# A change to a kernel

A Trainium2 kernel in raw Bass. Each change is traced through the code before it is run; then its result is given, and at the end why.

## The inputs

From the reference program:

~~~python
kernel_name = 'mk_prb_d1_jaxref_r8_15db8b'
_drawn_inputs = setup_inputs
def setup_inputs(seed: int=0):
    np.random.seed(seed)
    _w = jnp.asarray
    def _L0_attn_setup():
        import jax, jax.numpy as jnp
        import numpy as np
        B, S, D, H = (4, 256, 128, 16)
        DK = D // H
        def apply_rope(x, pos, inv_freq):
            sincos = pos[:, :, None].astype(jnp.float32) * inv_freq
            sin = jnp.repeat(jnp.sin(sincos), 2, axis=-1)[:, None]
            cos = jnp.repeat(jnp.cos(sincos), 2, axis=-1)[:, None]
            x_rot = jnp.stack([-x[..., 1::2], x[..., ::2]], axis=-1).reshape(x.shape)
            return x * cos + x_rot * sin
        key = jax.random.key(seed)
        ks = jax.random.split(key, 5)
        scale = 1.0 / np.sqrt(D)
        x = jax.random.normal(ks[0], (B, S, D), dtype=jnp.float32)
        W_q = jax.random.normal(ks[1], (D, D), dtype=jnp.float32) * scale
        W_k = jax.random.normal(ks[2], (D, D), dtype=jnp.float32) * scale
        W_v = jax.random.normal(ks[3], (D, D), dtype=jnp.float32) * scale
        W_o = jax.random.normal(ks[4], (D, D), dtype=jnp.float32) * scale
        return {'x': x, 'W_q': W_q, 'W_k': W_k, 'W_v': W_v, 'W_o': W_o}
    _L0_attn_in = _L0_attn_setup()
    def _L0_ffn_setup():
        import jax, jax.numpy as jnp
        import numpy as np
        E, K, D, F = (8, 2, 128, 512)
        EPS = 1e-06
        B, S = (2, 128)
        key = jax.random.key(seed)
        ks = jax.random.split(key, 6)
        s_in = 1.0 / np.sqrt(D)
        s_mid = 1.0 / np.sqrt(F)
        return {'x': jax.random.normal(ks[0], (B, S, D), dtype=jnp.float32), 'Wg': jax.random.normal(ks[1], (D, E), dtype=jnp.float32) * s_in, 'gamma': jnp.ones((E, D), dtype=jnp.float32), 'beta': jnp.zeros((E, D), dtype=jnp.float32), 'W1': jax.random.normal(ks[2], (E, D, F), dtype=jnp.float32) * s_in, 'b1': jnp.zeros((E, F), dtype=jnp.float32), 'W2': jax.random.normal(ks[3], (E, F, D), dtype=jnp.float32) * s_mid, 'b2': jnp.zeros((E, D), dtype=jnp.float32)}
    _L0_ffn_in = _L0_ffn_setup()
    _d = {'L0_attn_x': _L0_attn_in['x'], 'L0_attn_W_q': _L0_attn_in['W_q'], 'L0_attn_W_k': _L0_attn_in['W_k'], 'L0_attn_W_v': _L0_attn_in['W_v'], 'L0_attn_W_o': _L0_attn_in['W_o'], 'L0_ffn_Wg': _L0_ffn_in['Wg'], 'L0_ffn_gamma': _L0_ffn_in['gamma'], 'L0_ffn_beta': _L0_ffn_in['beta'], 'L0_ffn_W1': _L0_ffn_in['W1'], 'L0_ffn_b1': _L0_ffn_in['b1'], 'L0_ffn_W2': _L0_ffn_in['W2'], 'L0_ffn_b2': _L0_ffn_in['b2']}
    _x0 = _d['L0_attn_x']
    _d['L0_attn_x'] = jax.random.normal(jax.random.fold_in(jax.random.key(seed), 1), (4, 1024, 128), dtype=_x0.dtype)
    del _x0
    return _d
def setup_inputs(seed=0):
    import zlib
    import numpy as np
    out = dict(_drawn_inputs(seed))
    spreads = {'L0_ffn_gamma': (1.0, 0.2),
     'L0_ffn_beta': (0.0, 0.316),
     'L0_ffn_b1': (0.0, 0.319),
     'L0_ffn_b2': (0.0, 0.1)}
    factors = {}
    for name, (base, spread) in spreads.items():
        noise = np.random.default_rng([zlib.crc32(name.encode()), seed]).standard_normal(out[name].shape)
        drawn = base * np.exp(spread * noise) if base else spread * noise
        out[name] = jnp.asarray(drawn.astype(out[name].dtype))
    for name, factor in factors.items():
        out[name] = (out[name] * factor).astype(out[name].dtype)
    return out
~~~

## The kernel

This version passes the check below. Parts that the changes do not touch are left out, as marked.

~~~python
import math
from contextlib import ExitStack
import numpy as np
import concourse.bass as bass
from concourse import mybir
F32 = mybir.dt.float32
F32R = mybir.dt.float32r
I32 = mybir.dt.int32
U32 = mybir.dt.uint32
ALU = mybir.AluOpType
ACT = mybir.ActivationFunctionType
AX = mybir.AxisListType
P = 128
B, S, D = 4, 1024, 128
H, DK = 16, 8
E, F = 8, 512
T = B * S // P
TB = S // P
CH = 512
KB = S // P
FC = F // P
VW = DK + 1
QUADS = H // 4 * B
PER_QUAD = 2 * KB
PER_BATCH = 4 * PER_QUAD
STEPS = B * PER_BATCH
UNITS = 4
COPIES = 4
HIGH_BITS = -4096
ROPE_ORDER = ((0, 0), (0, 1), (1, 1), (1, 0))
SLOT_TILES = 72
ZERO_TILES = 18
W_LEN = F + F + FC + 2 + D
W2_AT, B1_AT, GA_AT, BE_AT, B2_AT = F, 2 * F, 2 * F + FC, 2 * F + FC + 1, 2 * F + FC + 2
LATE_E = 4
SCALE = 1.0 / math.sqrt(DK)
SAFE = 60.0
WO_AT, COLUMNS_AT = 3, 5
TURN_AT = {8 + 2 * k: (1 + k // 2, k % 2) for k in range(2 * (B - 1))}
VALUES_AT = {11 + k: (1 + k // 4, k % 4) for k in range(4 * (B - 1))}
TOP_AT = {4: 0, 15: 1, 19: 2, 23: 3}
ROUTE_AT, RANKS_AT, PLACE_AT, SLOTS_AT = 24, 25, 27, 28
RESIDUAL_AT = {47 + k: k for k in range(8)}
ROPE_AT = {PER_BATCH * b + 36 + 2 * r: (b + 1, r) for b in range(B - 1) for r in range(4)}
SPLIT_AT = {n + 1: piece for n, piece in ROPE_AT.items()}
BOUND_AT = {PER_BATCH * b + 44: b + 1 for b in range(B - 1)}
FLAG_AT = {PER_BATCH * b + 46: b + 1 for b in range(B - 1)}
PROJECT_AT = {PER_BATCH * (b + 1) + 3 + 2 * h: (b, h) for b in range(B - 1) for h in range(2)}
PROJECT_AT[STEPS - 4] = (B - 1, 0)
FFN_FROM = 68
KEPT = set(ROPE_AT) | set(FLAG_AT) | set(PROJECT_AT)
FFN_STEPS = [n for n in range(FFN_FROM, STEPS) if n not in KEPT][:2 * SLOT_TILES]
FFN_ONE = {n: k // 2 for k, n in enumerate(FFN_STEPS) if k % 2 == 0}
FFN_TWO = {n: k // 2 for k, n in enumerate(FFN_STEPS) if k % 2 == 1}
MERGE_AT = {STEPS - 12 + 4 * b: b for b in range(B - 1)}
def bank_uses():
    count, use = [0, 0], {}
    def take(k, *piece):
        count[k] += 1
        use[piece] = count[k]
    take(0, "turn", 0, 0)
    take(1, "turn", 0, 1)
    take(0, "bound", 0)
    for n in range(STEPS):
        if n == WO_AT:
            take(0, "wo")
        if n == COLUMNS_AT:
            take(1, "rows")
        if n in TURN_AT:
            take(0, "turn", *TURN_AT[n])
        if n in VALUES_AT:
            take(1, "values", *VALUES_AT[n])
        if n == RANKS_AT:
            take(1, "ranks")
        if n in ROPE_AT:
            take(0, "plain", *ROPE_AT[n])
            take(1, "rotated", *ROPE_AT[n])
        if n in FLAG_AT:
            take(0, "bound", FLAG_AT[n])
        if n in PROJECT_AT:
            take(0, "out", *PROJECT_AT[n])
        if n == FFN_FROM - 1:
            take(1, "tile", 0)
        if n in FFN_ONE:
            take(0, "one", FFN_ONE[n])
            if FFN_ONE[n] + 1 < SLOT_TILES:
                take(1, "tile", FFN_ONE[n] + 1)
        if n in FFN_TWO:
            take(1, "two", FFN_TWO[n])
    take(0, "out", B - 1, 1)
    return use
USE = bank_uses()
def build(nc, x_d, wq_d, wk_d, wv_d, wo_d, wg_d, gamma_d, beta_d, w1_d, b1_d, w2_d, b2_d, cos_d, sin_d, const_d,
          out_d):
    ctx = ExitStack()
    with ctx:
        def sb(name, shape, dt=F32):
            return ctx.enter_context(nc.sbuf_tensor(name, shape, dt))
        def sem(name):
            return ctx.enter_context(nc.semaphore(name))
        xs_d = nc.dram_tensor("slot_in", [SLOT_TILES * P, D], F32, kind="Internal").ap()
        ys_d = nc.dram_tensor("slot_out", [SLOT_TILES * P, D], F32, kind="Internal").ap()
# ... lines 103 to 107 left out
        hl = sb("hl", [P, 2, 2, S])
# ... lines 109 to 120 left out
        rank = work[:, 6 * T * E:8 * T * E].rearrange("p (a t e) -> p a t e", a=2, e=E)
        turned = [sb(f"turned{k}", [P, CH]) for k in range(2)]
        rotated = sb("rotated", [P, CH])
        cos, sin = sb("cos", [P, S]), sb("sin", [P, S])
        const = sb("const", [P, 4 * P])
        ident, before = const[:, 0:P], const[:, P:2 * P]
        head_of = const[:, 2 * P:2 * P + H]
        iota_e, iota_t = const[:, 3 * P:3 * P + E], const[:, 3 * P + E:3 * P + E + SLOT_TILES + 2]
        wr = sb("wr", [P, 4, D])
        wT = sb("wT", [P, 4, D])
        rows = sb("rows", [P, D])
        ones = sb("ones", [P, P])
        wvg = sb("wvg", [P, D + E])
# ... lines 134 to 138 left out
        oT = sb("oT", [P, 2 * CH])
# ... lines 140 to 146 left out
        exp_s = sb("exp_s", [P, 4, E])
        exp_i = sb("exp_i", [P, 2, E], I32)
        slot_f = sb("slot_f", [P, 2, T])
        slot = sb("slot", [P, 2, T], U32)
        owner_f = sb("owner_f", [1, 2, SLOT_TILES + 2])
        owner = sb("owner", [1, SLOT_TILES + 2], I32)
        biggest = sb("biggest", [P, 3])
        flag_f = sb("flag_f", [1, B])
        flag = sb("flag", [1, B], I32)
        shift = sb("shift", [P, S])
        mx = sb("mx", [P, 4 * TB])
        mrow = sb("mrow", [4 * TB, 3, P])
        sc = [ctx.enter_context(nc.psum_tensor(f"sc{k}", [P, 2 * CH], F32)) for k in range(2)]
        acc = [ctx.enter_context(nc.psum_tensor(f"acc{k}", [P, CH], F32)) for k in range(2)]
        bank = [ctx.enter_context(nc.psum_tensor(f"bank{k}", [P, CH], F32)) for k in range(2)]
        x_in = [sem(f"x_in{b}") for b in range(B)]
        const_in, wqk_in, wv_in, wo_in, gate_in, rope_in, rows_in, exp_in = (
            sem(n) for n in ("const_in", "wqk_in", "wv_in", "wo_in", "gate_in", "rope_in", "rows_in", "exp_in"))
# ... lines 165 to 167 left out
        v_one, shift_zero, xs_zero, zeroed = (sem(n) for n in ("v_one", "shift_zero", "xs_zero", "zeroed"))
        wqk_tr, wv_tr, wT_ok, wvg_ok, wo_sorted = (sem(n) for n in ("wqk_tr", "wv_tr", "wT_ok", "wvg_ok", "wo_sorted"))
        proj, rope_out, high_ok, low_ok = (sem(n) for n in ("proj", "rope_out", "high_ok", "low_ok"))
        v_mm, v_act, v_ok = (sem(n) for n in ("v_mm", "v_act", "v_ok"))
        bank_full = [sem(f"bank_full{k}") for k in range(2)]
        bank_taken = [sem(f"bank_taken{k}") for k in range(2)]
        bound_ok, flag_ok, table_in = sem("bound_ok"), sem("flag_ok"), sem("table_in")
        first_in = sem("first_in")
        stack_in = [sem(f"stack_in{k}") for k in range(2)]
        s_mm, e_ok, pv_mm, acc_out, oT_ok = (sem(n) for n in ("s_mm", "e_ok", "pv_mm", "acc_out", "oT_ok"))
        gap_ok, gate_exp, pick_ok, slot_ok, owner_ok = (sem(n) for n in ("gap_ok", "gate_exp", "pick_ok", "slot_ok",
                                                                         "owner_ok"))
        scattered, base_ok, w_ok, merged, out_ok = (sem(n) for n in ("scattered", "base_ok", "w_ok", "merged",
# ... lines 181 to 186 left out
        block = ctx.enter_context(nc.Block())
        def wait(eng, s, value):
            if value > 0:
                eng.wait_ge(s, value)
        def body_steps(b):
            return range(PER_BATCH * b - 1, PER_BATCH * (b + 1) - 1)
        @block.sync
        def _(sp):
# ... lines 195 to 201 left out
            def load_stack(q, cols, landed):
                g = q % 4
                for s in range(2):
                    for c in range(COPIES):
                        part = c // 2 if s == 0 else c % 2
                        sp.dma_start(stack[q % 2][s][c:P:COPIES, cols], hl[32 * g:32 * g + 32, s, part, cols]
                                     ).then_inc(landed, 16)
            sp.wait_ge(low_ok, 2)
            load_stack(0, slice(0, CH), first_in)
            sp.wait_ge(low_ok, 4)
            load_stack(0, slice(CH, S), stack_in[0])
            load_stack(1, slice(0, S), stack_in[1])
# ... lines 214 to 221 left out
            def load_pair(m):
                if m >= 2:
                    sp.wait_ge(bank_taken[1], USE["tile", 2 * (m - 2) + 1])
                sp.dma_start(xt[m % 2], xs_d[2 * m * P:(2 * m + 2) * P, :].rearrange("(u p) d -> p u d", p=P)
                             ).then_inc(xt_in[m % 2], 16)
            def store_pair(m):
                sp.wait_ge(bank_taken[1], USE["two", 2 * m + 1])
                sp.dma_start(ys_d[2 * m * P:(2 * m + 2) * P, :].rearrange("(u p) d -> p u d", p=P),
                             ys[m % 2]).then_inc(y_out[m % 2], 16)
            def store_max(q):
                b = q // 4
                sp.wait_ge(m_split[b], q % 4 + 1)
                for j in range(4):
                    for i in range(2):
                        sp.dma_start(shift[32 * j + i:32 * j + i + 1, :].rearrange("o (q c) -> o q c", c=P),
                                     mrow[TB * j:TB * (j + 1), 1 + i, :]).then_inc(m_in[b], 16)
# ... lines 238 to 316 left out
        def _(pe):
            def enter_bank(k, *piece):
                wait(pe, bank_taken[k], USE[piece] - 1)
            pe.wait_ge(const_in, 16)
            pe.wait_ge(wqk_in, 32)
            for k in range(2):
                last = nc.tensor.transpose(acc[0][:, k * D:(k + 1) * D], wr[:, k, :], ident)
            last.then_inc(wqk_tr, 1)
            pe.wait_ge(wv_in, 16)
            nc.tensor.transpose(acc[1][:, 0:D], wr[:, 2, :], ident).then_inc(wv_tr, 1)
            def turn(b, h):
                if b == 0:
                    pe.wait_ge((xn_dve, xn_act)[h], 4)
                else:
                    pe.wait_ge(xn_pool, TB * (b - 1) + 4 * (h + 1))
                k = h if b == 0 else 0
                enter_bank(k, "turn", b, h)
                for u in range(4):
                    last = nc.tensor.transpose(bank[k][:, u * P:(u + 1) * P], xn[:, TB * b + 4 * h + u, :], ident)
                last.then_inc(bank_full[k], 1)
            def xnT_is_there(b, h):
                pe.wait_ge(bank_taken[1 if (b, h) == (0, 1) else 0], USE["turn", b, h])
            def values_of(dst, b, m):
                for u in range(2):
                    t = TB * b + 2 * m + u
                    last = nc.tensor.matmul(dst[:, u * (D + E):(u + 1) * (D + E)], xnT[:, t * P:(t + 1) * P],
                                            wvg[:, :], start=True, stop=True)
                return last
            def values(b, m):
                xnT_is_there(b, m // 2)
                enter_bank(1, "values", b, m)
                values_of(bank[1], b, m).then_inc(bank_full[1], 1)
            def project_qk(dst, b, c, k):
                return nc.tensor.matmul(dst, wT[:, k, :], xnT[:, b * S + c * CH:b * S + (c + 1) * CH], start=True,
                                        stop=True)
            def rope(b, r):
                c, s = ROPE_ORDER[r]
                enter_bank(0, "plain", b, r)
                project_qk(bank[0][:, :], b, c, 2 * s).then_inc(bank_full[0], 1)
                enter_bank(1, "rotated", b, r)
                project_qk(bank[1][:, :], b, c, 2 * s + 1).then_inc(bank_full[1], 1)
            def check_bound(b):
                pe.wait_ge(bound_ok, b + 1)
                enter_bank(0, "bound", b)
                nc.tensor.matmul(bank[0][0:1, 0:H], biggest[:, 2:3], head_of, start=True, stop=True
                                 ).then_inc(bank_full[0], 1)
            turn(0, 0)
            turn(0, 1)
            pe.wait_ge(wT_ok, 6)
            for r in range(4):
                c, s = ROPE_ORDER[r]
                xnT_is_there(0, c)
                wait(pe, rope_out, r - 1)
                for k in range(2):
                    last = project_qk(sc[r % 2][:, k * CH:(k + 1) * CH], 0, c, 2 * s + k)
                last.then_inc(proj, 1)
            pe.wait_ge(wvg_ok, 1)
            pe.wait_ge(gate_in, 16)
            for m in range(4):
                wait(pe, v_act, 2 * (m - 1))
                values_of(acc[m % 2], 0, m).then_inc(v_mm, 1)
            check_bound(0)
            pe.wait_ge(rope_out, 4)
            def scores(n, u, slow):
                q, kb, half = n // PER_QUAD, n % KB, n // KB % 2
                qs, ks = stack[q % 2]
                at = slice(half * CH, (half + 1) * CH)
                for i in range(2):
                    r = 32 * (2 * u + i)
                    dst = sc[u][:, i * CH:(i + 1) * CH]
                    last = nc.tensor.matmul(dst, ks[r:r + 32, kb * P:(kb + 1) * P].bitcast(F32R),
                                            qs[r:r + 32, at].bitcast(F32R), start=True, stop=not slow)
                    if slow:
                        last = nc.tensor.matmul(dst, ones[r:r + 32, :].bitcast(F32R),
                                                shift[r:r + 32, at].bitcast(F32R), start=False, stop=True)
                last.then_inc(s_mm, 1)
            def maxima(q):
                b, base = q // 4, q % 4
                qs, ks = stack[q % 2]
                wait(pe, e_ok, 2 * PER_QUAD * q)
                pe.wait_ge(shift_zero, 1)
                pe.wait_ge(ones_ok, 1)
                for n in range(4 * TB):
                    j, t = n // TB, n % TB
                    wait(pe, m_red[b], 4 * TB * base + n - 1)
                    for half in range(2):
                        last = nc.tensor.matmul(sc[n % 2][:, half * CH:(half + 1) * CH],
# ... lines 404 to 407 left out
                pe.wait_ge(m_red[b], 4 * TB * (base + 1))
                nc.tensor.transpose(sc[0][0:4 * TB, 0:P], mx[:, :], ident).then_inc(m_tr[b], 1)
                pe.wait_ge(m_in[b], 16 * 8 * (base + 1))
            def weigh(n):
                qh, kb = n // KB, n % KB
                b, g = qh // 8, qh // 2 % 4
                if kb == 0:
                    wait(pe, acc_out, qh - 1)
                pe.wait_ge(e_ok, 2 * n + 2)
                for j in range(4):
# ... lines 418 to 421 left out
            def turn_wo():
                pe.wait_ge(wo_sorted, 1)
                enter_bank(0, "wo")
                nc.tensor.transpose(bank[0][:, 0:D], wo_by_head[:, :], ident).then_inc(bank_full[0], 1)
            def turn_rows():
                pe.wait_ge(rows_in, 48)
                enter_bank(1, "rows")
                nc.tensor.transpose(bank[1][:, 0:48], rows[0:48, :], ident[0:48, 0:48]).then_inc(bank_full[1], 1)
            def ranks():
                pe.wait_ge(pick_ok, 1)
                enter_bank(1, "ranks")
                nc.tensor.matmul(bank[1][:, 0:T * E], before, cnt[:, 0, :, :], start=True, stop=True)
                nc.tensor.matmul(bank[1][:, T * E:2 * T * E], ones[:, :], cnt[:, 0, :, :], start=True, stop=True
                                 ).then_inc(bank_full[1], 1)
            def tile_in(t):
                pe.wait_ge(xt_in[t // 2 % 2], 16 * (t // 4 + 1))
                enter_bank(1, "tile", t)
                nc.tensor.transpose(bank[1][:, 0:P], xt[t // 2 % 2][:, t % 2, :], ident).then_inc(bank_full[1], 1)
            def layer_one(t):
                pe.wait_ge(w_ok, t + 1)
                pe.wait_ge(bank_taken[1], USE["tile", t])
                enter_bank(0, "one", t)
                for c in range(FC):
                    last = nc.tensor.matmul(bank[0][:, c * P:(c + 1) * P], w_tile[t % 3][:, c * P:(c + 1) * P],
                                            xsT[t % 2], start=True, stop=True)
                last.then_inc(bank_full[0], 1)
            def layer_two(t):
                pe.wait_ge(bank_taken[0], USE["one", t])
                enter_bank(1, "two", t)
                for c in range(FC):
                    last = nc.tensor.matmul(bank[1][:, 0:D], hT[t % 2][:, c, :],
                                            w_tile[t % 3][:, W2_AT + c * D:W2_AT + (c + 1) * D],
                                            start=(c == 0), stop=(c == FC - 1))
                last.then_inc(bank_full[1], 1)
            def project_out(b, h):
                pe.wait_ge(oT_ok, 2 * b + h + 1)
                enter_bank(0, "out", b, h)
                for i in range(4):
                    last = nc.tensor.matmul(bank[0][:, i * D:(i + 1) * D],
                                            oT[:, h * CH + i * P:h * CH + (i + 1) * P], woT[:, :], start=True,
                                            stop=True)
                last.then_inc(bank_full[0], 1)
            def aside(n):
                if n == WO_AT:
# ... lines 466 to 470 left out
                if n in VALUES_AT:
                    values(*VALUES_AT[n])
                if n == RANKS_AT:
                    ranks()
                if n in ROPE_AT:
                    rope(*ROPE_AT[n])
                if n in FLAG_AT:
                    check_bound(FLAG_AT[n])
                if n in PROJECT_AT:
                    project_out(*PROJECT_AT[n])
                if n == FFN_FROM - 1:
                    tile_in(0)
                if n in FFN_ONE:
                    layer_one(FFN_ONE[n])
                    if FFN_ONE[n] + 1 < SLOT_TILES:
                        tile_in(FFN_ONE[n] + 1)
                if n in FFN_TWO:
                    layer_two(FFN_TWO[n])
            def attend(b, slow):
                for n in body_steps(b):
                    q = (n + 1) // PER_QUAD
                    if n + 1 == 0:
                        pe.wait_ge(first_in, 16 * 2 * COPIES)
                        if slow:
                            pe.wait_ge(stack_in[0], 16 * 2 * COPIES)
                    elif n + 1 == 4:
                        pe.wait_ge(stack_in[0], 16 * 2 * COPIES)
                    elif (n + 1) % PER_QUAD == 0:
                        pe.wait_ge(stack_in[q % 2], 16 * 2 * COPIES * (q // 2 + 1))
                    if slow and (n + 1) % PER_QUAD == 0:
                        maxima(q)
                    for u in range(2):
                        wait(pe, e_ok, 2 * n + u + 1)
                        scores(n + 1, u, slow)
                    if n == 0:
                        pe.wait_ge(v_act, 8)
                        pe.wait_ge(v_one, 1)
                        pe.wait_ge(acc_clear, 2)
                    if n >= 0:
                        if n % PER_BATCH == 0 and n > 0:
                            pe.wait_ge(v_ok, 4 * (n // PER_BATCH))
                        weigh(n)
                        aside(n)
            for b in range(B):
                pe.wait_ge(flag_ok, b + 1)
                fast = pe.value_load(flag[0:1, b:b + 1], min_val=0, max_val=1)
                with pe.If(fast == 1):
# ... lines 518 to 523 left out
        def _(act):
            act.dma_start(const[:, :], const_d).then_inc(const_in, 16)
            for k, w in enumerate((wq_d, wk_d)):
                act.dma_start(wr[:, k, :], w).then_inc(wqk_in, 16)
            act.dma_start(cos[:, :], cos_d).then_inc(rope_in, 16)
            act.dma_start(sin[:, :], sin_d).then_inc(rope_in, 16)
            act.wait_ge(const_in, 16)
            nc.scalar.activation(small[:, 1, 0:1], ident[:, 0:1], ACT.Exp).then_inc(table_in, 1)
            act.wait_ge(wqk_tr, 1)
            ps = acc[0][:, 0:2 * D].rearrange("p (k d) -> p k d", k=2)
            for s in range(2):
                nc.scalar.copy(wT[:, 2 * s, :], ps[:, s, :]).then_inc(wT_ok, 1)
                two = ps[:, s, :].rearrange("p (i r) -> p i r", r=2)
                rot = wT[:, 2 * s + 1, :].rearrange("p (i r) -> p i r", r=2)
                nc.scalar.mul(rot[:, :, 0], two[:, :, 1], -1.0).then_inc(wT_ok, 1)
                nc.scalar.copy(rot[:, :, 1], two[:, :, 0]).then_inc(wT_ok, 1)
            act.wait_ge(wv_tr, 1)
            nc.scalar.copy(wvg[:, 0:D], acc[1][:, 0:D]).then_inc(wvg_ok, 1)
            act.wait_ge(ln_ok, 1)
            for t in range(4, TB):
                nc.scalar.activation(xn[:, t, :], x[:, t, :], ACT.Identity, scale=small[:, 6, t:t + 1],
                                     bias=small[:, 8, t:t + 1]).then_inc(xn_act, 1)
            act.wait_ge(bank_full[1], USE["turn", 0, 1])
            nc.scalar.copy(xnT[:, CH:2 * CH], bank[1][:, :]).then_inc(bank_taken[1], 1)
            for m in range(4):
                act.wait_ge(v_mm, m + 1)
                src = acc[m % 2][:, 0:2 * (D + E)].rearrange("p (t c) -> p t c", t=2)
                nc.scalar.copy(v9[:, 0, 2 * m:2 * m + 2, :, 0:DK],
                               src[:, :, 0:D].rearrange("p t (h d) -> p t h d", h=H)).then_inc(v_act, 1)
                nc.scalar.copy(score[:, 2 * m:2 * m + 2, :], src[:, :, D:D + E]).then_inc(v_act, 1)
            act.wait_ge(table_in, 1)
            for n in range(STEPS):
                for u in range(2):
                    act.wait_ge(s_mm, 2 * n + u + 1)
                    nc.scalar.activation(ring[:, (2 * n + u) % UNITS, :, :],
                                         sc[u][:, :].rearrange("p (h c) -> p h c", h=2),
                                         ACT.Exp, scale=SCALE).then_inc(e_ok, 1)
                if n == RANKS_AT:
                    act.wait_ge(gap_ok, 1)
                    nc.scalar.activation(small[:, 1, :], small[:, 0, :], ACT.Exp).then_inc(gate_exp, 1)
        @block.vector
        def _(v):
            chain = [0]
            def link(ins):
                chain[0] += 1
                ins.then_inc(dve, 1)
                v.wait_ge(dve, chain[0])
            def bank_is_full(k, *piece):
                v.wait_ge(bank_full[k], USE[piece])
            nc.vector.memset(ones[:, :], 1.0).then_inc(ones_ok, 1)
            def rsqrt(src, dst, ts):
                val, tmp, half = small[:, src, ts], small[:, 10, ts], small[:, 12, ts]
                y = small[:, dst, ts]
                nc.vector.tensor_scalar(half, val, -0.5, None, ALU.mult)
                link(nc.vector.tensor_scalar(tmp.bitcast(I32), val.bitcast(I32), 1, None, ALU.arith_shift_right))
                link(nc.vector.tensor_scalar(y.bitcast(I32), tmp.bitcast(I32), -1.0, float(0x5f3759df), ALU.mult,
                                             ALU.add))
                for _ in range(3):
                    link(nc.vector.tensor_tensor(tmp, y, y, ALU.mult))
                    link(nc.vector.tensor_tensor(tmp, tmp, half, ALU.mult))
                    link(nc.vector.scalar_tensor_tensor(out=y, in0=tmp, scalar=1.5, in1=y, op0=ALU.add, op1=ALU.mult))
            def moments(b):
                v.wait_ge(x_in[b], 16)
                for t in range(TB * b, TB * (b + 1)):
                    last = nc.vector.bn_stats(stats[:, t, :], x[:, t, :])
                link(last)
                for t in range(TB * b, TB * (b + 1)):
                    last = nc.vector.bn_aggr(mv[:, t, :], stats[:, t, :])
                link(last)
            def factors(ts):
                link(nc.vector.tensor_scalar(small[:, 9, ts], mv[:, ts, 1], 1e-5, None, ALU.add))
                rsqrt(9, 6, ts)
                nc.vector.scalar_tensor_tensor(out=small[:, 8, ts], in0=mv[:, ts, 0], scalar=-1.0,
                                               in1=small[:, 6, ts], op0=ALU.mult, op1=ALU.mult).then_inc(ln_ok, 1)
            def split_high(r):
                c, s = ROPE_ORDER[r]
                at = slice(c * CH, (c + 1) * CH)
                return nc.vector.tensor_scalar(hl[:, s, 0, at].bitcast(I32), turned[r % 2][:, :].bitcast(I32),
                                               HIGH_BITS, None, ALU.bitwise_and)
            def bound(b):
                for s in range(2):
                    last = nc.vector.tensor_reduce(biggest[:, s:s + 1], hl[:, s, 0, :], AX.X, ALU.max,
                                                   apply_absolute_value=True)
                link(last)
                nc.vector.tensor_tensor(biggest[:, 2:3], biggest[:, 0:1], biggest[:, 1:2], ALU.mult
                                        ).then_inc(bound_ok, 1)
            def decide(b):
                bank_is_full(0, "bound", b)
                nc.vector.reduce_max(flag_f[:, b:b + 1], bank[0][0:1, 0:H], AX.X).then_inc(bank_taken[0], 1)
                v.wait_ge(bank_taken[0], USE["bound", b])
                nc.vector.tensor_scalar(flag[:, b:b + 1], flag_f[:, b:b + 1], 0.998 * SAFE / SCALE, None, ALU.is_le
                                        ).then_inc(flag_ok, 1)
            moments(0)
            factors(slice(0, TB))
            v.wait_ge(ln_ok, 1)
            for t in range(4):
                nc.vector.tensor_scalar(xn[:, t, :], x[:, t, :], small[:, 6, t:t + 1], small[:, 8, t:t + 1],
                                        ALU.mult, ALU.add).then_inc(xn_dve, 1)
            bank_is_full(0, "turn", 0, 0)
            nc.vector.tensor_copy(xnT[:, 0:CH], bank[0][:, :]).then_inc(bank_taken[0], 1)
            v.wait_ge(rope_in, 32)
            for r in range(4):
                c, s = ROPE_ORDER[r]
                at = slice(c * CH, (c + 1) * CH)
                v.wait_ge(proj, r + 1)
                wait(v, low_ok, r - 1)
                nc.vector.tensor_tensor(turned[r % 2][:, :], sc[r % 2][:, 0:CH], cos[:, at], ALU.mult)
                nc.vector.tensor_tensor(rotated[:, :], sc[r % 2][:, CH:2 * CH], sin[:, at], ALU.mult
                                        ).then_inc(rope_out, 1)
                v.wait_ge(rope_out, r + 1)
                link(nc.vector.tensor_tensor(turned[r % 2][:, :], turned[r % 2][:, :], rotated[:, :], ALU.add))
                split_high(r).then_inc(high_ok, 1)
            v.wait_ge(high_ok, 4)
            bound(0)
            decide(0)
            v.wait_ge(v_act, 8)
            for k in range(2):
                nc.vector.memset(acc[k][:, :], 0.0).then_inc(acc_clear, 1)
            for b in range(1, B):
                moments(b)
# ... lines 644 to 651 left out
            def maxima(q):
                b, base = q // 4, q % 4
                for n in range(4 * TB):
                    v.wait_ge(m_mm[b], 4 * TB * base + n + 1)
                    nc.vector.reduce_max(mx[:, n:n + 1], sc[n % 2][:, :], AX.X).then_inc(m_red[b], 1)
                v.wait_ge(m_tr[b], base + 1)
                wait(v, m_in[b], 16 * 8 * base)
                nc.vector.tensor_scalar(mrow[:, 0, :], sc[0][0:4 * TB, 0:P], -1.0, None, ALU.mult
                                        ).then_inc(m_chain[b], 1)
# ... lines 661 to 678 left out
            def take_wo():
                bank_is_full(0, "wo")
                nc.vector.tensor_copy(woT[:, :], bank[0][:, 0:D]).then_inc(bank_taken[0], 1)
            def take_rows():
                bank_is_full(1, "rows")
                nc.vector.tensor_copy(w_all[:, :, B1_AT:B1_AT + FC],
                                      bank[1][:, 0:32].rearrange("p (e c) -> p e c", e=E))
                nc.vector.tensor_copy(w_all[:, :, GA_AT], bank[1][:, 32:40])
                nc.vector.tensor_copy(w_all[:, :, BE_AT], bank[1][:, 40:48]).then_inc(bank_taken[1], 1)
            def take_turned(b, h):
                bank_is_full(0, "turn", b, h)
                at = b * S + h * CH
                nc.vector.tensor_copy(xnT[:, at:at + CH], bank[0][:, :]).then_inc(bank_taken[0], 1)
            def take_values(b, m):
                t = TB * b + 2 * m
                bank_is_full(1, "values", b, m)
                src = bank[1][:, 0:2 * (D + E)].rearrange("p (t c) -> p t c", t=2)
                nc.vector.tensor_copy(v9[:, b, 2 * m:2 * m + 2, :, 0:DK],
                                      src[:, :, 0:D].rearrange("p t (h d) -> p t h d", h=H)).then_inc(v_ok, 1)
                nc.vector.tensor_copy(score[:, t:t + 2, :], src[:, :, D:D + E]).then_inc(bank_taken[1], 1)
            def tops(b):
                if b > 0:
                    v.wait_ge(bank_taken[1], USE["values", b, 3])
                for t in range(TB * b, TB * (b + 1)):
                    last = nc.vector.max(top[:, t, :], score[:, t, :])
                link(last)
                for t in range(TB * b, TB * (b + 1)):
                    last = nc.vector.max_index(topi[:, t, :], top[:, t, :], score[:, t, :])
                link(last)
# ... lines 708 to 716 left out
            def take_ranks():
                bank_is_full(1, "ranks")
                nc.vector.tensor_copy(rank[:, :, :, :], bank[1][:, :].rearrange("p (a t e) -> p a t e", a=2, e=E)
                                      ).then_inc(bank_taken[1], 1)
            def gates():
                v.wait_ge(gate_exp, 1)
                e, w1, w2, ws = small[:, 1, :], small[:, 2, :], small[:, 3, :], small[:, 4, :]
                link(nc.vector.tensor_scalar(w2, e, 1.0, None, ALU.add))
                link(nc.vector.reciprocal(w1, w2))
                link(nc.vector.tensor_tensor(w2, e, w1, ALU.mult))
                link(nc.vector.tensor_tensor(ws, w1, w2, ALU.add))
                link(nc.vector.tensor_tensor(ws, ws, small[:, 11, :], ALU.mult))
# ... lines 729 to 770 left out
            def residuals(k):
                v.wait_ge(xh_ok, 4 * k + 4)
                for t in range(4 * k, 4 * k + 4):
                    nc.vector.scalar_tensor_tensor(out=x[:, t, :], in0=xn[:, t, :], scalar=small[:, 4, t:t + 1],
                                                   in1=x[:, t, :], op0=ALU.mult, op1=ALU.add).then_inc(base_ok, 1)
            def take_rope(b, r):
                c = ROPE_ORDER[r][0]
                at = slice(c * CH, (c + 1) * CH)
                bank_is_full(0, "plain", b, r)
                nc.vector.tensor_tensor(turned[r % 2][:, :], bank[0][:, :], cos[:, at], ALU.mult
                                        ).then_inc(bank_taken[0], 1)
                bank_is_full(1, "rotated", b, r)
                nc.vector.tensor_tensor(rotated[:, :], bank[1][:, :], sin[:, at], ALU.mult
                                        ).then_inc(bank_taken[1], 1)
            def split(b, r):
                c, s = ROPE_ORDER[r]
                at = slice(c * CH, (c + 1) * CH)
                v.wait_ge(bank_taken[0], USE["plain", b, r])
                v.wait_ge(bank_taken[1], USE["rotated", b, r])
                link(nc.vector.tensor_tensor(turned[r % 2][:, :], turned[r % 2][:, :], rotated[:, :], ALU.add))
                for k in range(2):
                    v.wait_ge(stack_in[k], 16 * 2 * COPIES * 2 * b)
                link(split_high(r))
                nc.vector.tensor_tensor(hl[:, s, 1, at], turned[r % 2][:, :], hl[:, s, 0, at], ALU.subtract
                                        ).then_inc(low_ok, 1)
            def add_out(b, h):
                t = TB * b + 4 * h
                bank_is_full(0, "out", b, h)
                nc.vector.tensor_tensor(x[:, t:t + 4, :], bank[0][:, :].rearrange("p (t d) -> p t d", t=4),
                                        x[:, t:t + 4, :], ALU.add).then_inc(bank_taken[0], 1)
            def weights(t):
                e = v.value_load(owner[0:1, t:t + 1], min_val=0, max_val=E - 1)
                nc.vector.tensor_copy(w_tile[t % 3], w_all[:, bass.ds(e, 1), :].rearrange("p o w -> p (o w)")
                                      ).then_inc(w_ok, 1)
            def columns(t):
                bank_is_full(1, "tile", t)
                v.wait_ge(w_ok, t + 1)
                nc.vector.tensor_scalar(xsT[t % 2], bank[1][:, 0:P], w_tile[t % 3][:, GA_AT:GA_AT + 1],
                                        w_tile[t % 3][:, BE_AT:BE_AT + 1], ALU.mult, ALU.add
                                        ).then_inc(bank_taken[1], 1)
            def relu(t):
                bank_is_full(0, "one", t)
                for c in range(FC):
                    last = nc.vector.tensor_scalar(hT[t % 2][:, c, :], bank[0][:, c * P:(c + 1) * P],
                                                   w_tile[t % 3][:, B1_AT + c:B1_AT + c + 1], 0.0, ALU.add, ALU.max)
                last.then_inc(bank_taken[0], 1)
            def rows_out(t):
                bank_is_full(1, "two", t)
                if t % 2 == 0:
                    wait(v, y_out[t // 2 % 2], 16 * (t // 4))
                nc.vector.tensor_tensor(ys[t // 2 % 2][:, t % 2, :], bank[1][:, 0:D],
                                        w_tile[t % 3][:, B2_AT:B2_AT + D], ALU.add).then_inc(bank_taken[1], 1)
            def merge(b):
                v.wait_ge(gathered[b], 16 * 2 * TB)
                for src, wk in ((xn, 2), (second, 3)):
                    for t in range(TB * b, TB * (b + 1)):
                        last = nc.vector.scalar_tensor_tensor(out=x[:, t, :], in0=src[:, t, :],
                                                              scalar=small[:, wk, t:t + 1], in1=x[:, t, :],
                                                              op0=ALU.mult, op1=ALU.add)
                    if wk == 2:
                        link(last)
                last.then_inc(merged, 1)
            def aside(n):
# ... lines 834 to 853 left out
                if n in RESIDUAL_AT:
                    residuals(RESIDUAL_AT[n])
                if n in ROPE_AT:
                    take_rope(*ROPE_AT[n])
                if n in SPLIT_AT:
                    split(*SPLIT_AT[n])
                if n in BOUND_AT:
                    v.wait_ge(low_ok, 4 * (BOUND_AT[n] + 1))
                    bound(BOUND_AT[n])
                if n in FLAG_AT:
                    decide(FLAG_AT[n])
                if n in PROJECT_AT:
                    add_out(*PROJECT_AT[n])
                if n == FFN_FROM - 1:
                    v.wait_ge(scattered, 16 * 2 * T)
                    v.wait_ge(base_ok, T)
                    v.wait_ge(exp_in, 16 * 3 * E)
                    v.wait_ge(owner_ok, 1)
                    weights(0)
                    columns(0)
                    weights(1)
                if n in FFN_ONE:
                    t = FFN_ONE[n]
                    relu(t)
                    if t + 1 < SLOT_TILES:
                        columns(t + 1)
                    if t + 2 < SLOT_TILES:
                        weights(t + 2)
                if n in FFN_TWO:
                    rows_out(FFN_TWO[n])
                if n in MERGE_AT:
                    merge(MERGE_AT[n])
            for b in range(B):
                v.wait_ge(flag_ok, b + 1)
                fast = v.value_load(flag[0:1, b:b + 1], min_val=0, max_val=1)
                for n in body_steps(b):
# ... lines 890 to 898 left out
def positions():
    return np.arange(S).reshape(P, TB).T.reshape(S)
def rope_tables():
    inv_freq = (np.float32(1.0) / np.power(np.float32(10000.0), np.arange(0, DK, 2, dtype=np.float32)
                                           / np.float32(DK))).astype(np.float32)
    angle = positions().astype(np.float32)[None, :] * np.tile(np.repeat(inv_freq, 2), H)[:, None]
    return np.cos(angle).astype(np.float32), np.sin(angle).astype(np.float32)
def constants():
    c = np.zeros((P, 4 * P), np.float32)
    i = np.arange(P)
    c[:, 0:P] = np.eye(P)
    c[:, P:2 * P] = i[:, None] < i[None, :]
    c[:, 2 * P:2 * P + H] = (i[:, None] // DK) == np.arange(H)[None, :]
    c[:, 3 * P:3 * P + E] = np.arange(E)
    c[:, 3 * P + E:3 * P + E + SLOT_TILES + 2] = np.arange(SLOT_TILES + 2)
    return c
INPUTS = ["L0_attn_x", "L0_attn_W_q", "L0_attn_W_k", "L0_attn_W_v", "L0_attn_W_o", "L0_ffn_Wg", "L0_ffn_gamma",
          "L0_ffn_beta", "L0_ffn_W1", "L0_ffn_b1", "L0_ffn_W2", "L0_ffn_b2"]
def kernel(**inputs):
# ... lines 918 to 921 left out
    cos, sin = rope_tables()
    given = [(n, np.ascontiguousarray(inputs[n])) for n in INPUTS]
    given += [("rope_cos", cos), ("rope_sin", sin), ("shape_constants", constants())]
    for name, a in given:
        arrays[name] = a
        args.append(nc.dram_tensor(name, a.shape, mybir.dt.from_np(a.dtype), kind="ExternalInput").ap())
    args.append(nc.dram_tensor("out", (B, S, D), F32, kind="ExternalOutput").ap())
# ... lines 929 to 931 left out
~~~

## The check

Each version is built for the chip and then run in the instruction-level simulator with its race detector on. The run must end, and the outputs must be finite and agree with the reference within bounds. A version can fail by a data race, a semaphore race, a deadlock, NaN or inf, wrong values, a read of memory that it has not written, or a refusal by the build. The simulator fills memory that was never written with NaN and refuses most reads of bytes that still belong to an earlier tile.

## Change 1, to the kernel above

~~~diff
--- before.py
+++ after.py
@@ -5,6 +5,7 @@
 from concourse import mybir
 F32 = mybir.dt.float32
 F32R = mybir.dt.float32r
+BF16 = mybir.dt.bfloat16
 I32 = mybir.dt.int32
 U32 = mybir.dt.uint32
 ALU = mybir.AluOpType
@@ -43,7 +44,7 @@
 RESIDUAL_AT = {47 + k: k for k in range(8)}
 ROPE_AT = {PER_BATCH * b + 36 + 2 * r: (b + 1, r) for b in range(B - 1) for r in range(4)}
 SPLIT_AT = {n + 1: piece for n, piece in ROPE_AT.items()}
-BOUND_AT = {PER_BATCH * b + 44: b + 1 for b in range(B - 1)}
+NORM_AT = {n + 3: piece for n, piece in ROPE_AT.items()}
 FLAG_AT = {PER_BATCH * b + 46: b + 1 for b in range(B - 1)}
 PROJECT_AT = {PER_BATCH * (b + 1) + 3 + 2 * h: (b, h) for b in range(B - 1) for h in range(2)}
 PROJECT_AT[STEPS - 4] = (B - 1, 0)
@@ -60,6 +61,7 @@
         use[piece] = count[k]
     take(0, "turn", 0, 0)
     take(1, "turn", 0, 1)
+    take(0, "norm", 0)
     take(0, "bound", 0)
     for n in range(STEPS):
         if n == WO_AT:
@@ -75,18 +77,20 @@
         if n in ROPE_AT:
             take(0, "plain", *ROPE_AT[n])
             take(1, "rotated", *ROPE_AT[n])
+        if n in NORM_AT:
+            take(0, "norm", *NORM_AT[n])
         if n in FLAG_AT:
             take(0, "bound", FLAG_AT[n])
         if n in PROJECT_AT:
             take(0, "out", *PROJECT_AT[n])
         if n == FFN_FROM - 1:
             take(1, "tile", 0)
+        if n in FFN_TWO:
+            take(1, "two", FFN_TWO[n])
         if n in FFN_ONE:
             take(0, "one", FFN_ONE[n])
             if FFN_ONE[n] + 1 < SLOT_TILES:
                 take(1, "tile", FFN_ONE[n] + 1)
-        if n in FFN_TWO:
-            take(1, "two", FFN_TWO[n])
     take(0, "out", B - 1, 1)
     return use
 USE = bank_uses()
@@ -124,7 +128,7 @@
         cos, sin = sb("cos", [P, S]), sb("sin", [P, S])
         const = sb("const", [P, 4 * P])
         ident, before = const[:, 0:P], const[:, P:2 * P]
-        head_of = const[:, 2 * P:2 * P + H]
+        head_row = const[:, 2 * P:2 * P + 2 * H]
         iota_e, iota_t = const[:, 3 * P:3 * P + E], const[:, 3 * P + E:3 * P + E + SLOT_TILES + 2]
         wr = sb("wr", [P, 4, D])
         wT = sb("wT", [P, 4, D])
@@ -150,7 +154,10 @@
         slot = sb("slot", [P, 2, T], U32)
         owner_f = sb("owner_f", [1, 2, SLOT_TILES + 2])
         owner = sb("owner", [1, SLOT_TILES + 2], I32)
-        biggest = sb("biggest", [P, 3])
+        head_of = sb("head_of", [P, 2 * H], BF16)
+        square = oT[:, :].bitcast(BF16).rearrange("p (r c) -> p r c", r=4)
+        norms = sb("norms", [P, 1])
+        norm_b = sb("norm_b", [1, 3, H])
         flag_f = sb("flag_f", [1, B])
         flag = sb("flag", [1, B], I32)
         shift = sb("shift", [P, S])
@@ -171,7 +178,8 @@
         v_mm, v_act, v_ok = (sem(n) for n in ("v_mm", "v_act", "v_ok"))
         bank_full = [sem(f"bank_full{k}") for k in range(2)]
         bank_taken = [sem(f"bank_taken{k}") for k in range(2)]
-        bound_ok, flag_ok, table_in = sem("bound_ok"), sem("flag_ok"), sem("table_in")
+        sum_ok, sq_ok, flag_ok, table_in, head_ok = (
+            sem(n) for n in ("sum_ok", "sq_ok", "flag_ok", "table_in", "head_ok"))
         first_in = sem("first_in")
         stack_in = [sem(f"stack_in{k}") for k in range(2)]
         s_mm, e_ok, pv_mm, acc_out, oT_ok = (sem(n) for n in ("s_mm", "e_ok", "pv_mm", "acc_out", "oT_ok"))
@@ -355,11 +363,14 @@
                 project_qk(bank[0][:, :], b, c, 2 * s).then_inc(bank_full[0], 1)
                 enter_bank(1, "rotated", b, r)
                 project_qk(bank[1][:, :], b, c, 2 * s + 1).then_inc(bank_full[1], 1)
+            def head_norm(b, r):
+                c, s = ROPE_ORDER[r]
+                j = 32 * (2 * s + c)
+                pe.wait_ge(sq_ok, 4 * b + r + 1)
+                return nc.tensor.matmul(bank[0][j:j + 32, :], head_of[:, :], square[:, r, :], start=True, stop=True)
             def check_bound(b):
-                pe.wait_ge(bound_ok, b + 1)
                 enter_bank(0, "bound", b)
-                nc.tensor.matmul(bank[0][0:1, 0:H], biggest[:, 2:3], head_of, start=True, stop=True
-                                 ).then_inc(bank_full[0], 1)
+                nc.tensor.transpose(bank[0][0:1, 0:P], norms[:, :], ident).then_inc(bank_full[0], 1)
             turn(0, 0)
             turn(0, 1)
             pe.wait_ge(wT_ok, 6)
@@ -367,15 +378,23 @@
                 c, s = ROPE_ORDER[r]
                 xnT_is_there(0, c)
                 wait(pe, rope_out, r - 1)
+                wait(pe, sq_ok, r - 1)
                 for k in range(2):
                     last = project_qk(sc[r % 2][:, k * CH:(k + 1) * CH], 0, c, 2 * s + k)
                 last.then_inc(proj, 1)
+            pe.wait_ge(head_ok, 1)
+            enter_bank(0, "norm", 0)
+            for r in range(4):
+                last = head_norm(0, r)
+            last.then_inc(bank_full[0], 1)
             pe.wait_ge(wvg_ok, 1)
             pe.wait_ge(gate_in, 16)
-            for m in range(4):
+            for m in range(2):
+                values_of(acc[m % 2], 0, m).then_inc(v_mm, 1)
+            check_bound(0)
+            for m in range(2, 4):
                 wait(pe, v_act, 2 * (m - 1))
                 values_of(acc[m % 2], 0, m).then_inc(v_mm, 1)
-            check_bound(0)
             pe.wait_ge(rope_out, 4)
             def scores(n, u, slow):
                 q, kb, half = n // PER_QUAD, n % KB, n // KB % 2
@@ -474,18 +493,21 @@
                     ranks()
                 if n in ROPE_AT:
                     rope(*ROPE_AT[n])
+                if n in NORM_AT:
+                    enter_bank(0, "norm", *NORM_AT[n])
+                    head_norm(*NORM_AT[n]).then_inc(bank_full[0], 1)
                 if n in FLAG_AT:
                     check_bound(FLAG_AT[n])
                 if n in PROJECT_AT:
                     project_out(*PROJECT_AT[n])
                 if n == FFN_FROM - 1:
                     tile_in(0)
+                if n in FFN_TWO:
+                    layer_two(FFN_TWO[n])
                 if n in FFN_ONE:
                     layer_one(FFN_ONE[n])
                     if FFN_ONE[n] + 1 < SLOT_TILES:
                         tile_in(FFN_ONE[n] + 1)
-                if n in FFN_TWO:
-                    layer_two(FFN_TWO[n])
             def attend(b, slow):
                 for n in body_steps(b):
                     q = (n + 1) // PER_QUAD
@@ -545,6 +567,9 @@
                                      bias=small[:, 8, t:t + 1]).then_inc(xn_act, 1)
             act.wait_ge(bank_full[1], USE["turn", 0, 1])
             nc.scalar.copy(xnT[:, CH:2 * CH], bank[1][:, :]).then_inc(bank_taken[1], 1)
+            for r in range(4):
+                act.wait_ge(proj, r + 1)
+                nc.scalar.activation(square[:, r, :], sc[r % 2][:, 0:CH], ACT.Square).then_inc(sq_ok, 1)
             for m in range(4):
                 act.wait_ge(v_mm, m + 1)
                 src = acc[m % 2][:, 0:2 * (D + E)].rearrange("p (t c) -> p t c", t=2)
@@ -558,6 +583,10 @@
                     nc.scalar.activation(ring[:, (2 * n + u) % UNITS, :, :],
                                          sc[u][:, :].rearrange("p (h c) -> p h c", h=2),
                                          ACT.Exp, scale=SCALE).then_inc(e_ok, 1)
+                if n in SPLIT_AT:
+                    b, r = SPLIT_AT[n]
+                    act.wait_ge(sum_ok, 4 * (b - 1) + r + 1)
+                    nc.scalar.activation(square[:, r, :], turned[r % 2][:, :], ACT.Square).then_inc(sq_ok, 1)
                 if n == RANKS_AT:
                     act.wait_ge(gap_ok, 1)
                     nc.scalar.activation(small[:, 1, :], small[:, 0, :], ACT.Exp).then_inc(gate_exp, 1)
@@ -571,6 +600,8 @@
             def bank_is_full(k, *piece):
                 v.wait_ge(bank_full[k], USE[piece])
             nc.vector.memset(ones[:, :], 1.0).then_inc(ones_ok, 1)
+            v.wait_ge(const_in, 16)
+            nc.vector.tensor_copy(head_of[:, :], head_row).then_inc(head_ok, 1)
             def rsqrt(src, dst, ts):
                 val, tmp, half = small[:, src, ts], small[:, 10, ts], small[:, 12, ts]
                 y = small[:, dst, ts]
@@ -601,17 +632,23 @@
                 return nc.vector.tensor_scalar(hl[:, s, 0, at].bitcast(I32), turned[r % 2][:, :].bitcast(I32),
                                                HIGH_BITS, None, ALU.bitwise_and)
             def bound(b):
-                for s in range(2):
-                    last = nc.vector.tensor_reduce(biggest[:, s:s + 1], hl[:, s, 0, :], AX.X, ALU.max,
-                                                   apply_absolute_value=True)
-                link(last)
-                nc.vector.tensor_tensor(biggest[:, 2:3], biggest[:, 0:1], biggest[:, 1:2], ALU.mult
-                                        ).then_inc(bound_ok, 1)
+                bank_is_full(0, "norm", b)
+                nc.vector.reduce_max(norms[:, :], bank[0][:, :], AX.X).then_inc(bank_taken[0], 1)
+            def part_bound(b, r):
+                c, s = ROPE_ORDER[r]
+                j = 32 * (2 * s + c)
+                bank_is_full(0, "norm", b, r)
+                nc.vector.reduce_max(norms[j:j + 32, :], bank[0][j:j + 32, :], AX.X).then_inc(bank_taken[0], 1)
             def decide(b):
                 bank_is_full(0, "bound", b)
-                nc.vector.reduce_max(flag_f[:, b:b + 1], bank[0][0:1, 0:H], AX.X).then_inc(bank_taken[0], 1)
+                of_rows = bank[0][0:1, 0:P].rearrange("o (s c h) -> o s c h", s=2, c=2)
+                for k in range(2):
+                    last = nc.vector.reduce_max(norm_b[:, k, :], of_rows[:, k, :, 0:H].rearrange("o c h -> o h c"), AX.X)
+                last.then_inc(bank_taken[0], 1)
                 v.wait_ge(bank_taken[0], USE["bound", b])
-                nc.vector.tensor_scalar(flag[:, b:b + 1], flag_f[:, b:b + 1], 0.998 * SAFE / SCALE, None, ALU.is_le
+                link(nc.vector.tensor_tensor(norm_b[:, 2, :], norm_b[:, 0, :], norm_b[:, 1, :], ALU.mult))
+                link(nc.vector.reduce_max(flag_f[:, b:b + 1], norm_b[:, 2, :], AX.X))
+                nc.vector.tensor_scalar(flag[:, b:b + 1], flag_f[:, b:b + 1], (SAFE / SCALE) ** 2, None, ALU.is_le
                                         ).then_inc(flag_ok, 1)
             moments(0)
             factors(slice(0, TB))
@@ -633,8 +670,8 @@
                 v.wait_ge(rope_out, r + 1)
                 link(nc.vector.tensor_tensor(turned[r % 2][:, :], turned[r % 2][:, :], rotated[:, :], ALU.add))
                 split_high(r).then_inc(high_ok, 1)
-            v.wait_ge(high_ok, 4)
-            bound(0)
+                if r == 2:
+                    bound(0)
             decide(0)
             v.wait_ge(v_act, 8)
             for k in range(2):
@@ -787,7 +824,9 @@
                 at = slice(c * CH, (c + 1) * CH)
                 v.wait_ge(bank_taken[0], USE["plain", b, r])
                 v.wait_ge(bank_taken[1], USE["rotated", b, r])
-                link(nc.vector.tensor_tensor(turned[r % 2][:, :], turned[r % 2][:, :], rotated[:, :], ALU.add))
+                nc.vector.tensor_tensor(turned[r % 2][:, :], turned[r % 2][:, :], rotated[:, :], ALU.add
+                                        ).then_inc(sum_ok, 1)
+                v.wait_ge(sum_ok, 4 * (b - 1) + r + 1)
                 for k in range(2):
                     v.wait_ge(stack_in[k], 16 * 2 * COPIES * 2 * b)
                 link(split_high(r))
@@ -857,9 +896,8 @@
                     take_rope(*ROPE_AT[n])
                 if n in SPLIT_AT:
                     split(*SPLIT_AT[n])
-                if n in BOUND_AT:
-                    v.wait_ge(low_ok, 4 * (BOUND_AT[n] + 1))
-                    bound(BOUND_AT[n])
+                if n in NORM_AT:
+                    part_bound(*NORM_AT[n])
                 if n in FLAG_AT:
                     decide(FLAG_AT[n])
                 if n in PROJECT_AT:
@@ -872,6 +910,8 @@
                     weights(0)
                     columns(0)
                     weights(1)
+                if n in FFN_TWO:
+                    rows_out(FFN_TWO[n])
                 if n in FFN_ONE:
                     t = FFN_ONE[n]
                     relu(t)
@@ -879,8 +919,6 @@
                         columns(t + 1)
                     if t + 2 < SLOT_TILES:
                         weights(t + 2)
-                if n in FFN_TWO:
-                    rows_out(FFN_TWO[n])
                 if n in MERGE_AT:
                     merge(MERGE_AT[n])
             for b in range(B):
~~~

### Trace

1. The diff in order.
- Names: `BF16` added; `BOUND_AT` replaced by `NORM_AT` (ROPE step + 3).
- `bank_uses`: bank 0 gains `"norm", 0` and twelve `"norm", b, r`; "two" is counted before "one".
- Buffers: `head_of` becomes a bf16 [128, 32] buffer copied from `head_row`; `square` is a bf16 view [128, 4, 512] of `oT`; `norms` and `norm_b` are new; `biggest` goes.
- Semaphores: `sum_ok`, `sq_ok`, `head_ok` come, `bound_ok` goes.
- PE: `head_norm`, a transpose in `check_bound`, a `sq_ok` wait in the projection loop, values split around `check_bound(0)`, FFN order swapped.
- ScalarE: four Square activations at the start and one per SPLIT step.
- VectorE: the `head_of` copy, new `bound`, `part_bound`, `decide`; `split` signals `sum_ok`; the `high_ok` and `low_ok` waits are dropped; FFN order swapped.

2. Shapes. `oT` is 1024 fp32, 4096 bytes per partition; as bf16 that is 2048 = 4 × 512, so `square[:, r, :]` has CH columns. `head_row` is const columns 256..287: 16 head indicators, then 16 columns that `np.zeros` leaves zero, before `iota_e` at 384. The matmul has K=128, M=32, N=512, both operands bf16, fp32 output in one bank, at partitions 0, 32, 64 or 96. SBUF growth is a few hundred bytes. ScalarE writes bf16 to SBUF, not PSUM, so the narrow-write rule is not met.

3. Who writes `head_of` before its first read? VectorE waits `const_in` 16 and increments `head_ok`; PE has `pe.wait_ge(head_ok, 1)` before `head_norm(0, 0)`. ScalarE issues the const DMA first and needs nothing from VectorE for it.

4. Bank 0 counts at the start. turn(0,0)=1, norm 0=2, bound 0=3. PE enters norm after `bank_taken[0]` 1, issues four matmuls on four quadrants, and increments `bank_full[0]` to 2 on the last. `bound(0)` waits 2 and raises taken to 2. `check_bound(0)` waits 2, raising full to 3; `decide(0)` waits 3. Norm rows are all written: r=0..3 give j=0, 64, 96, 32.

5. Can `if r == 2: bound(0)` deadlock? It sits before VectorE's r=3 work. PE's projection r=3 needs `rope_out` ≥ 2 and `sq_ok` ≥ 2; `rope_out` is 3 by then. ScalarE reaches square r=3 after `proj` 4, making `sq_ok` 4, and PE's norms follow. No edge asks for VectorE's r=3. ScalarE takes values only after its squares, and PE's third and fourth value matmuls wait `v_act` 2 and 4, which follow. It progresses.

6. Reuse of `sc`. Projection r=2 overwrites `sc[0]` after `rope_out` 1 and `sq_ok` 1; r=3 overwrites `sc[1]` after 2 and 2. The first scores follow `rope_out` 4, and `head_norm(0, 3)` waited `sq_ok` 4. Writes are ordered after both readers.

7. Are the two readers ordered with each other? ScalarE does `act.wait_ge(proj, r + 1)` and reads `sc[r % 2][:, 0:CH]`; VectorE does `v.wait_ge(proj, r + 1)` and multiplies the same columns by `cos`. Nothing separates them, and the Trainium skill's PSUM page says two engines in one bank and quadrant collide, reads against reads included. No bytes change, so an ordinary race on data is absent; a checker that models bank occupancy for two reads would stop here. This stays open.

8. A middle batch, b=1. ROPE at 36, 38, 40, 42; SPLIT at 37, 39, 41, 43; NORM at 39, 41, 43, 45; FLAG at 46. At 37 VectorE adds into `turned[0]`, `sum_ok` becomes 1; ScalarE waits 4·0+0+1 = 1 and makes `sq_ok` 5. PE at 39 waits 4·1+0+1 = 5. For b=2, r=0 the values are 5 and 9; for b=3, r=3 they are 12 and 16. All agree with the emitted counts.

9. Does ScalarE's wait stall its own producer? At n=37 it comes after both exps of 37, so `e_ok` is 76. PE's aside(37) needs `e_ok` 2·37+2 = 76. Split 37 needs rope 36 only, and `sum_ok` is raised before the `stack_in` waits. At 101 VectorE splits before the FFN pieces. No cycle appears among printed lines.

10. `turned[0]` is rewritten by `take_rope(b, 2)` at 40. `part_bound(b, 0)` at 39 waits a `bank_full` raised by a PE matmul that had waited the square. `turned[1]` has 41 before 42 likewise. The read by ScalarE is closed.

11. Do the three orders of bank 0 agree? The table, PE and VectorE all take rope, norm, flag, out, then FFN. At 103 norm and FFN can meet, since NORM is not in `KEPT`; norm precedes "one" in all three. A step is never both `FFN_ONE` and `FFN_TWO`, so the swap changes no sequence.

12. `oT` shared with `square`. Projections of batch b, for b = 0 and 1, read `oT` at 64(b+1)+3 and +5; the next square write is at 64(b+1)+37. `add_out` waited for those matmuls before VectorE raised `sum_ok`, so that side is ordered. For batch 0 outputs, squares are written at 37..43 and read by 45. The writer of `oT` (`tail`) is left out; two `oT_ok` counts per batch from non-DMA steps suggest a write once per half, whose last key block ends at 55 or 63. That is consistent but not proven by printed lines.

13. `norms` parts. `check_bound` enters after `bank_taken[0]` reaches USE−1, which includes norm r=3 at 45, so all 128 rows are landed. The next overwrite follows `decide`, which waited the transpose.

14. `decide`. Columns 0..127 split as s, c, 32; the first 16 of each 32 are reduced over c into `norm_b[:, k, :]`. `bank_taken` wait, then two `link`s cover each dependent read. Squared head norms bound the squared score by Cauchy-Schwarz; the limit is (60·√8)² = 28800. Rotation keeps norms, so batch 0 may use unrotated values. With normalized x, products are near a thousand or two, so the fast branch is chosen; bf16 rounding is harmless.

15. Removed waits. The `high_ok` and `low_ok` waits guarded `bound` reading `hl`, which no longer happens. Later overwrites of `hl` wait `stack_in`, behind `low_ok` on the sync queue.

16. Weighing. Counts, order and values close in every printed place. The riskiest new access is the Square read of `sc[r % 2][:, 0:CH]` beside VectorE's read; overwriting is closed by `wait(pe, sq_ok, r - 1)`, but the simultaneous bank read is not ordered. Second comes the `oT` alias with its hidden writer. The forecast is a pass, with a bank conflict as the chief alternative.

Verdict before the run: it passes the check (chance of passing: 66 in 100).

### Result

The version failed with a data race.

~~~text
PsumBankConflict: PSUM bank conflict (core 0): Activation READ(sc0) and the earlier DVE READ(sc0) both use PSUM bank 0, partitions 0-31, and nothing orders them: the earlier instruction is DVE instruction #38 and engine Activation is only synchronized with DVE instructions through #37.
Prior Instruction I-13553 : DVE TensorTensor wait:S[proj]>=1 out=[dt.float32@turned0_set:[[512, 128], [1, 512]]] in=[dt.float32@sc0_set:[[1024, 128], [1, 512]], dt.float32@cos_set:[[1024, 128], [1, 512]]] op=AluOpType.mult 
Current Instruction I-12424 : ACT Activation wait:S[proj]>=1 out=[dt.bfloat16@oT_set:[[2048, 128], [1, 512]]] in=[dt.float32@sc0_set:[[1024, 128], [1, 512]], 0, 1, 0] func=ActivationFunctionType.Square  update:S[sq_ok]++1
~~~

## Trying a fix

Step 7 found this fault. The earlier READ(sc0), DVE instruction #38, is the `cos` multiply; the Activation READ(sc0) is the Square. Both wait only `proj` 1; ScalarE is synchronized through #37. VectorE must wait for the square: ScalarE waiting `rope_out` would deadlock at `bound(0)`.

~~~diff
--- before.py
+++ after.py
@@ -664,4 +664,5 @@
                 at = slice(c * CH, (c + 1) * CH)
                 v.wait_ge(proj, r + 1)
+                v.wait_ge(sq_ok, r + 1)
                 wait(v, low_ok, r - 1)
                 nc.vector.tensor_tensor(turned[r % 2][:, :], sc[r % 2][:, 0:CH], cos[:, at], ALU.mult)
~~~

VectorE's multiply of each round now follows that round's square, and both bank reads are ordered in all four rounds. No cycle arises: the fourth square needs `rope_out` 2 only, so `sq_ok` 4 still precedes `bound(0)`. `sq_ok` is raised by ScalarE alone, in order, and its counts stay. The remaining risk is a second fault hidden until now, chiefly the left-out writer of `oT` against `square`. A pass is likely. Chance of passing: 84 in 100.

The patched version passed the check.

The added wait puts ScalarE's square of each round before VectorE's products, and the check no longer reports the conflict; the patched version was not run on a chip. The patch cures the fault, but gives up the overlap of the `sin` product, in the other bank, with the square. "must wait" is too strong: with `bound(0)` after the loop, ScalarE could wait `rope_out`. "needs `rope_out` 2 only" omits `sq_ok` 2 on PE's projection, which `rope_out` 2 implies in the patched version.

## Why change 1 failed

A PSUM bank and quadrant admits one engine at a time, two reads included, as the Trainium skill's PSUM page states. Before the change VectorE alone read `sc` after `proj`; ScalarE's first read of it, the `Exp`, came behind PE's `pe.wait_ge(rope_out, 4)`. A chip would be exposed to harm whenever the two reads overlap, which the common `proj` gate allows; this was not run on a chip.

The trace in hindsight. Step 7 recalled that two reads collide, then ended with "This stays open". Step 16 forecast a pass all the same. The unchecked assumption was that the checker might not model two reads of one bank.

Step 7's remark that no bytes change sets the case apart from an ordinary race, but a bank conflict needs no write.

The second risk named, `square` as a view of `oT`, remains in the patched version. The writer of `oT` is in lines left out, so the pass, and not the printed code, speaks for that order.

To carry over. When a change gives a second engine an access to a PSUM bank and quadrant that another engine uses, reads included, look for a wait or a chain of waits that orders the two accesses. A common wait on the producer does not order them.
